# A change to a kernel

A Trainium2 kernel in raw Bass. Each change is traced through the code before it is run; then its result is given, and at the end why.

## The inputs

From the reference program:

~~~python
kernel_name = 'mk_adj_preln_d1_adj_r2_0ad647'
_drawn_inputs = setup_inputs
def setup_inputs(seed: int=0):
    np.random.seed(seed)
    _w = jnp.asarray
    def _rec_inputs():
        import jax
        import jax.numpy as jnp
        _gk = jax.random.key(seed)
        x = 7.22e-05 + 1 * jax.random.normal(jax.random.fold_in(_gk, 1), (64, 128, 1024), jnp.float32)
        _a = jax.random.bernoulli(jax.random.fold_in(_gk, 2), 0.0625, (128, 128))
        _a = jnp.logical_or(_a, jnp.swapaxes(_a, -1, -2))
        _a = jnp.logical_or(_a, jnp.eye(128, dtype=bool))
        _af = _a.astype(jnp.float32)
        _af = _af * jax.random.uniform(jax.random.fold_in(_gk, 3), (128, 128), jnp.float32, 0.05, 0.27663)
        adj = _af
        return (x, adj)
    x, adj = _rec_inputs()
    def _L0_gnn_setup():
        import jax, jax.numpy as jnp
        import numpy as np
        N, B, T = (1024, 16, 128)
        key = jax.random.key(seed)
        k1, k2, k3, k4 = jax.random.split(key, 4)
        x = jax.random.normal(k1, (B, T, N), dtype=jnp.float32)
        weight = jax.random.normal(k2, (T, T), dtype=jnp.float32) * (1.0 / np.sqrt(T))
        bias = jax.random.normal(k3, (T,), dtype=jnp.float32) * 0.01
        u = jax.random.uniform(k4, (N * N, 2), dtype=jnp.float32, minval=1e-06, maxval=1.0 - 1e-06)
        gumbel = -jnp.log(-jnp.log(u))
        return {'x': x, 'weight': weight, 'bias': bias, 'gumbel': gumbel}
    _L0_gnn_all = _L0_gnn_setup()
    _L0_gnn_in = {k: v for k, v in _L0_gnn_all.items() if k in ('bias', 'gumbel')}
    del _L0_gnn_all
    return {'x': x, 'adj': adj, 'L0_gnn_bias': _L0_gnn_in['bias'], 'L0_gnn_gumbel': _L0_gnn_in['gumbel']}
def setup_inputs(seed=0):
    import zlib
    import numpy as np
    out = dict(_drawn_inputs(seed))
    spreads = {}
    factors = {'L0_gnn_bias': 8.0, 'L0_gnn_gumbel': 12.466}
    for name, (base, spread) in spreads.items():
        noise = np.random.default_rng([zlib.crc32(name.encode()), seed]).standard_normal(out[name].shape)
        drawn = base * np.exp(spread * noise) if base else spread * noise
        out[name] = jnp.asarray(drawn.astype(out[name].dtype))
    for name, factor in factors.items():
        out[name] = (out[name] * factor).astype(out[name].dtype)
    return out
~~~

## The kernel

This version passes the check below. Parts that the changes do not touch are left out, as marked.

~~~python
from contextlib import ExitStack
import concourse.bass as bass
from concourse import mybir
FP32 = mybir.dt.float32
BF16 = mybir.dt.bfloat16
FP16 = mybir.dt.float16
ALU = mybir.AluOpType
ACT = mybir.ActivationFunctionType
AX_X = mybir.AxisListType.X
def gnn_kernel(nc, x, weight, bias, gumbel, out):
    B, T, N = x.shape
    C = N // 128
    HALF = 512
    QUARTER = 256
    PAIRS = B // 2
    EPS = 1e-5
    GROUP = 4
    ROUNDS = PAIRS // GROUP
    KEPT = 2 * ROUNDS
    XPAIRS = 8
    FOURS = XPAIRS // 2
    HPAIRS = 4
    LATE = 2
    QUADS = PAIRS // 2
    SPILLED = [0, 2] + list(range(GROUP, PAIRS - GROUP, GROUP))
    AHEAD = [1, 3]
    LATE_PAIRS = [PAIRS - 2, PAIRS - 1]
    ORDER = (LATE_PAIRS + AHEAD + SPILLED
# ... lines 29 to 39 stand in the diff
    gum = gumbel.rearrange("(c p d) k -> c p (d k)", c=C, p=128)
    bias_col = bias.rearrange("(p a) -> p a", a=1)
    ctx = ExitStack()
    with ctx:
        def sb(name, shape, dt=FP32):
            return ctx.enter_context(nc.sbuf_tensor(name, shape, dt))
        def sem(name):
            return ctx.enter_context(nc.semaphore(name))
        ident = sb("ident", [128, 128])
        identb = sb("identb", [128, 128], BF16)
        identh = sb("identh", [128, 128], FP16)
        ones = sb("ones", [128, 128])
        w_sb = sb("w_sb", [128, T])
# ... lines 53 to 59 left out
        node = sb("node", [128, 10, C])
        dmax = sb("dmax", [128, 4])
        main = sb("main", [128, 27136])
# ... lines 63 to 65 left out
        xin = view(main, 0, XPAIRS * 2 * N).rearrange("p (s b n) -> p s b n", s=XPAIRS, b=2)
        h1 = view(main, 16 * N, HPAIRS * 2 * N).rearrange("p (s b n) -> p s b n", s=HPAIRS, b=2)
        dmax_diag = view(main, 26 * N + QUARTER, 128)
        early = view(main, 12 * N, 2 * N).rearrange("p (s k n) -> p s k n", s=2, k=4)
        hsum = view(main, 24 * N, N)
        wide = view(main, 25 * N, N)
        columns = hsum
        kept = view(bmem, 0, KEPT * N).rearrange("p (k n) -> p k n", k=KEPT)
        above = view(bmem, 0, C * N).rearrange("p (c n) -> p c n", c=C)
        graph = above
        adj = view(main, 4 * N, 4 * N).bitcast(BF16).rearrange("p (c n) -> p c n", c=C)
        nmask = view(main, 8 * N, 4 * N).bitcast(BF16).rearrange("p (c n) -> p c n", c=C)
        GSLOTS = 4
        gin = view(bmem, 16 * N + HALF, GSLOTS * 2 * N).rearrange("p (s n k) -> p s n k", s=GSLOTS, k=2)
        right = view(main, 12 * N, 2 * N).bitcast(FP16)
        KC = C // 2
        FROM = [max(i + 1, KC) for i in range(C)]
        RIGHT = [128 * sum(C - FROM[j] for j in range(i)) for i in range(C)]
        factor = view(main, 0, 8 * N).rearrange("p (s b n) -> p s b n", s=2, b=4)
        xres = view(main, 8 * N, XSLOTS * 2 * N).rearrange("p (s b n) -> p s b n", s=XSLOTS, b=2)
        hbuf = view(main, 14 * N, HSLOTS * N).rearrange("p (s n) -> p s n", s=HSLOTS)
        sum1 = view(main, 17 * N, N).rearrange("p (b n) -> p b n", b=2)
        sum2 = view(main, 18 * N, N).rearrange("p (b n) -> p b n", b=2)
        ring = view(main, 19 * N, RING * N).rearrange("p (s k n) -> p s k n", s=RING, k=4)
        u_keep = view(main, 22 * N, 7 * QUARTER)
# ... lines 91 to 97 stand in the diff
        def rows_cols(tile, i, j):
            return tile[:, 2 * i:2 * i + 2, QUARTER * j:QUARTER * (j + 1)]
        def blocks(tile):
            return {(i, j): rows_cols(tile, i, j) for i in range(2) for j in range(2)}
        def extra(k, n):
            return view(bmem, 8 * N + k * HALF, n * HALF)
        def four_rows(k):
            return extra(k, 4).rearrange("p (c n) -> p c n", c=KC)
        B11, B21 = blocks(graph[:, 0:KC, 0:HALF]), blocks(graph[:, KC:C, 0:HALF])
        B12, B22 = blocks(graph[:, 0:KC, HALF:N]), blocks(graph[:, KC:C, HALF:N])
# ... lines 108 to 117 left out
        def a_block(quad, i, j):
            return factor[:, quad % 2, 2 * i:2 * i + 2, HALF * j:HALF * (j + 1)]
# ... lines 120 to 123 left out
        def sums_of(quad, slot):
            n = 7 * quad + slot
            home = early[:, EARLY.index(n)] if n in EARLY else ring[:, n % RING]
            return tuple(home[:, k, :] for k in range(4))
        XBANK, YBANK, ZBANK, WBANK = 0, 3, 6, 7
        ON_Y = (False, False, True, True, False, True, False)
        FRESH = (0, 4)
        def piece(slot, b):
            if b == 3:
                return ps[:, ZBANK, QUARTER * ON_Y[slot]:QUARTER * ON_Y[slot] + QUARTER]
            return ps[:, (YBANK if ON_Y[slot] else XBANK) + b, :]
        def done(quad, slot, b):
            return 28 * quad + 4 * slot + b + 1
        def result(quad, i, j):
            at = (2 * quad + i) % XSLOTS
            return xres[:, at, :, HALF * j:HALF * (j + 1)]
# ... lines 140 to 178 left out
        s_sym = sem("s_sym")
        s_nm = sem("s_nm")
        s_cnt = sem("s_cnt")
        s_pmax = sem("s_pmax")
        s_gmax = sem("s_gmax")
        s_every = sem("s_every")
        s_maxed = sem("s_maxed")
        s_com = sem("s_com")
        s_right = sem("s_right")
# ... lines 188 to 202 stand in the diff
        s_relu = sem("s_relu")
        s_chunk = sem("s_chunk")
        s_weighed = sem("s_weighed")
        s_outer = sem("s_outer")
        s_comb = sem("s_comb")
        s_prod = sem("s_prod")
        s_zero = sem("s_zero")
        s_ycopy = sem("s_ycopy")
        s_ukeep = sem("s_ukeep")
        s_vkeep = sem("s_vkeep")
        s_first2 = sem("s_first2")
# ... lines 214 to 219 left out
        s_st = [sem(f"s_st{k}") for k in range(XSLOTS)]
        block = ctx.enter_context(nc.Block())
        def wait(eng, s, value):
            if not isinstance(value, int) or value > 0:
                eng.wait_ge(s, value)
# ... lines 225 to 232 left out
                body(r)
        def blk(j):
            return slice(128 * j, 128 * j + 128)
        def half(j):
            return slice(HALF * j, HALF * j + HALF)
        def squares(i, c0, c1):
            return bank((0, 2, 6, 4, 0, 2, 4, 0)[i], 2)[:, c0:c1]
        def first_col(i):
            return 0 if i < KC else 128 * i
# ... lines 242 to 251 stand in the diff
                sp.wait_ge(s_kept, 2 * g + 2)
                sp.dma_start(spill[g, :, :], kept[:, 2 * g:2 * g + 2, :].rearrange("p k n -> p (k n)")
                             ).then_inc(s_spill[g], 16)
            for p in range(PAIRS):
                if p >= XPAIRS:
                    sp.wait_ge(s_h, 2 * (p - XPAIRS) + 2)
                if p < SINGLE:
                    sp.dma_start(xin[:, p, 0, :], x[2 * p, :, :]).then_inc(s_x_first[p], 16)
                    sp.dma_start(xin[:, p, 1, :], x[2 * p + 1, :, :]).then_inc(s_x[p], 16)
                    if p == SINGLE - 1:
                        sp.dma_start(w_sb[:, :], weight).then_inc(s_in, 16)
                        sp.dma_start(bias_sb[:, :], bias_col).then_inc(s_in, 16)
                else:
                    sp.dma_start(xin[:, p % XPAIRS, :, :], x[2 * p:2 * p + 2, :, :].rearrange("b t n -> t b n")
                                 ).then_inc(s_x[p % XPAIRS], 16)
            def load_gumbel(i):
                sp.dma_start(gin[:, i % GSLOTS, :, :].rearrange("p n k -> p (n k)"), gum[i, :, :]
                             ).then_inc(s_g[i % GSLOTS], 16)
            for i in range(0, GSLOTS, 2):
                load_gumbel(i)
                load_gumbel(i + 1)
                spill_group(i)
                spill_group(i + 1)
            for i in range(GSLOTS, C):
                sp.wait_ge(s_above, i - GSLOTS + 1)
                load_gumbel(i)
            for g in range(GSLOTS, KEPT // 2):
                spill_group(g)
            def load_h(j):
                if j >= HSLOTS:
                    sp.wait_ge(s_chunk, 2 * (j - HSLOTS) + 2)
                sp.dma_start(hbuf[:, j % HSLOTS, :], x[STREAM[j], :, :]).then_inc(s_hload[j % HSLOTS], 16)
            def load_res(i):
                if i >= XSLOTS:
                    sp.wait_ge(s_st[i % XSLOTS], 16 * (i // XSLOTS))
                sp.dma_start(xres[:, i % XSLOTS, :, :],
                             x[2 * ORDER[i]:2 * ORDER[i] + 2, :, :].rearrange("b t n -> t b n")
                             ).then_inc(s_res[i % XSLOTS], 16)
            def columns_of(tile, b0, b1, j):
                return tile[b0:b1, :, half(j)].rearrange("b t n -> t b n")
            def store_last():
                i, quad = PAIRS - 1, QUADS - 1
                to = out[2 * ORDER[i]:2 * ORDER[i] + 2, :, :]
                sp.wait_ge(s_low, 16 * quad + 16)
                sp.dma_start(columns_of(to, 0, 2, 1), result(quad, 1, 1)).then_inc(s_st[i % XSLOTS], 16)
                sp.wait_ge(s_end, 6)
                sp.dma_start(columns_of(to, 0, 1, 0), result(quad, 1, 0)[:, 0:1, :]).then_inc(s_st[i % XSLOTS], 16)
                sp.wait_ge(s_end, 8)
                sp.dma_start(columns_of(to, 1, 2, 0), result(quad, 1, 0)[:, 1:2, :]).then_inc(s_st[i % XSLOTS], 16)
            def store(i):
                quad = i // 2
                if i % 2:
                    sp.wait_ge(s_low, 16 * quad + 16)
                else:
                    sp.wait_ge(s_pool, 8 * quad + 8)
                sp.dma_start(out[2 * ORDER[i]:2 * ORDER[i] + 2, :, :].rearrange("b t n -> t b n"),
                             xres[:, i % XSLOTS, :, :]).then_inc(s_st[i % XSLOTS], 16)
            sp.wait_ge(s_sum, 2)
            for j in range(HSLOTS):
                load_h(j)
            sp.wait_ge(s_bits, 1)
            load_res(0)
# ... lines 314 to 339 stand in the diff
            store(PAIRS - 2)
            store_last()
            for k in range(XSLOTS):
                sp.wait_ge(s_st[k], 16 * (len(range(k, PAIRS, XSLOTS)) + (2 if k == (PAIRS - 1) % XSLOTS else 0)))
        @block.gpsimd
        def _(pool):
            pool.memset(ones[:, :], 1.0).then_inc(s_const, 1)
            pool.memset(eps_sb[:, :], EPS / 4).then_inc(s_const, 1)
            pool.memset(hsum[:, :], 0.0).then_inc(s_const, 1)
            pool.wait_ge(s_const, 3)
# ... lines 350 to 354 left out
            def add_even(r):
                for k in range(XPAIRS):
                    pair = r * XPAIRS + k
                    pool.wait_ge(s_h, pair * 2 + 1)
                    wait(pool, s_even, pair)
                    pool.tensor_tensor(hsum[:, :], hsum[:, :], h1[:, k % HPAIRS, 0, :], ALU.add).then_inc(s_even, 1)
            rounds(pool, PAIRS // XPAIRS, add_even)
            pool.wait_ge(s_unit, 2)
            for i in range(GSLOTS, C):
                pool.wait_ge(s_spill[i // 2], 16)
# ... lines 365 to 371 stand in the diff
                pool.tensor_tensor(wide[:, :], graph[:, 0, :] if i == 1 else wide[:, :], graph[:, i, :], ALU.add
                                   ).then_inc(s_colsum, 1)
            def add(out_, in_, count):
                pool.tensor_tensor(out_, out_, in_, ALU.add).then_inc(s_pool, 1)
                return count + 1
            def finish_here(quad, j):
                y = result(quad, 0, j)
                n = 8 * quad + 4 * j
                if n:
                    pool.wait_ge(s_pool, n)
                pool.wait_ge(s_first2, 4 * quad + 2 * j + 2)
# ... lines 383 to 390 left out
            for quad in range(QUADS):
# ... lines 392 to 394 left out
        def _(act):
            act.wait_ge(s_const, 2)
            act.activation(dmax[:, 3:4], eps_sb[:, :], ACT.Sqrt)
            def std(g, turn, b0=0, b1=4):
                act.wait_ge(s_mv, turn + 1)
                act.activation(half_std[:, g % 2, b0:b1], mv[:, g % 2, b0:b1, 1], ACT.Sqrt, bias=eps_sb[:, :],
                               scale=0.25).then_inc(s_std, 1)
            def relu(k, pair, four, both_of=(0, 1)):
                act.wait_ge(s_row, four + 1)
                wait(act, s_even, pair - HPAIRS + 1)
                wait(act, s_odd, pair - HPAIRS + 1)
# ... lines 406 to 409 left out
            def first(r):
                start = isinstance(r, int) and r == 0
                end = isinstance(r, int) and r > 0
                for g in range(FOURS):
# ... lines 414 to 425 left out
                    elif not start and g % 2 == 0:
                        keep(r * 2 + g // 2, 0)
                        keep(r * 2 + g // 2, 1)
            def keep(g, b):
                n = g * 2 + b
                act.wait_ge(s_hw, n + 1)
                act.activation(kept[:, bass.ds(n, 1), :], bank(2 + 2 * b, 2).rearrange("p (a n) -> p a n", a=1),
                               ACT.Copy).then_inc(s_kept, 1)
# ... lines 434 to 438 left out
            for f in range(2):
                act.wait_ge(s_sum, f + 1)
                act.activation(wide[:, half(f)], hsum[:, half(f)], ACT.Square, scale=1.0 / B).then_inc(s_sq, 1)
            def keep_late(n, first_bank):
                act.wait_ge(s_late_hw, n + 1)
                act.activation(factor[:, 0, n, :], bank(first_bank, 2), ACT.Copy).then_inc(s_late, 1)
            keep_late(0, 2)
            act.wait_ge(s_guard, 1)
            act.activation(node[:, 1, :], node[:, 0, :], ACT.Sqrt).then_inc(s_root, 1)
            keep_late(1, 4)
            keep_late(2, 0)
            def relu_of(j):
                at, n = j % HSLOTS, STREAM[j]
                act.wait_ge(s_hload[at], 16 * (j // HSLOTS + 1))
                act.activation(hbuf[:, at, :], hbuf[:, at, :], ACT.Relu, bias=shift[:, n:n + 1],
                               scale=rstd[:, n:n + 1]).then_inc(s_relu, 1)
            keep_late(3, 0)
            def count(i):
# ... lines 457 to 459 left out
                act.activation(hsum[:, :], nmask[:, i, :], ACT.Copy, accum_out=node[:, 6, i:i + 1]
# ... lines 461 to 463 left out
            def square_right(i):
                if i < C - 1:
                    act.wait_ge(s_right, i + 1)
                act.activation(squares(i, first_col(i), N), squares(i, first_col(i), N), ACT.Square).then_inc(s_csq, 1)
            def square_left(i, j0, j1):
                act.wait_ge(s_left, i - KC + 1)
                act.activation(squares(i, 128 * j0, 128 * j1), turned(i)[:, 128 * j0:128 * j1], ACT.Square
                               ).then_inc(s_lsq, 1)
            for i in range(C):
                act.wait_ge(s_com, i + 1)
                if i < C - 1:
                    act.activation(right[:, RIGHT[i]:RIGHT[i + 1]], squares(i, 128 * FROM[i], N), ACT.Copy
                                   ).then_inc(s_right, 1)
                if i == C - 1:
                    square_left(i, 0, KC)
                    square_left(i, KC, i)
                elif i >= KC:
                    square_left(i, 0, i)
                square_right(i)
            relu_of(0)
            relu_of(1)
            act.wait_ge(s_guard, 2)
            act.activation(node[:, 1, :], node[:, 0, :], ACT.Sqrt).then_inc(s_root, 1)
            def move(to, from_, bias, s):
                if bias:
                    act.activation(to[:, 0:QUARTER], from_[:, 0:QUARTER], ACT.Identity, bias=bias_sb[:, :])
                    act.activation(to[:, QUARTER:HALF], from_[:, QUARTER:HALF], ACT.Copy).then_inc(s, 1)
# ... lines 491 to 504 stand in the diff
                act.wait_ge(s_rep, 3 + f)
                act.activation(columns[:, half(f)], ps[:, 1 + f, :], ACT.Copy).then_inc(s_repc, 1)
            weigh(0, AFTER)
            def copy_y(quad, b):
                act.wait_ge(s_prod, done(quad, 0, b))
                if quad == 0:
                    act.wait_ge(s_bits, 1)
                elif b:
                    act.wait_ge(s_fin, 8 * quad - 8 + (8, 6, 5)[b - 1])
                else:
                    act.wait_ge(s_first2, 4 * quad)
                move(piece(2, b), piece(0, b), False, s_ycopy)
            def keep_first_two(quad, slot, before):
                act.wait_ge(s_prod, done(quad, slot, 0))
                if before > 0:
                    act.wait_ge(s_pool, before)
                source = piece(slot, 0)
                act.activation(first_two[:, 0:QUARTER], source[:, 0:QUARTER], ACT.Identity, bias=bias_sb[:, :]
                               ).then_inc(s_first2, 1)
                act.activation(first_two[:, QUARTER:HALF], source[:, QUARTER:HALF], ACT.Copy).then_inc(s_first2, 1)
            def keep_bank(quad, slot, b, to, before, s):
                act.wait_ge(s_prod, done(quad, slot, b))
                if b == 0 and before > 0:
                    act.wait_ge(s_low, before)
# ... lines 529 to 534 stand in the diff
                weigh(quad, (1, 1))
                keep_first_two(quad, 1, 8 * quad)
                weigh(quad, (1, 3))
                for b in range(4):
                    keep_bank(quad, 2, b, u_keep, 16 * quad, s_ukeep)
                    weigh(quad, (2, b))
                for b in range(4):
                    keep_bank(quad, 3, b, v_keep, 16 * quad - 8, s_vkeep)
                    weigh(quad, (3, b))
                weigh(quad, (4, 1))
# ... lines 545 to 548 left out
        def _(dve):
# ... lines 550 to 553 left out
            def aggregate(g, b0=0, b1=4):
                for b in range(b0, b1):
                    last = dve.bn_aggr(mv[:, g % 2, b, :], stats[:, g % 2, b, :])
                last.then_inc(s_mv, 1)
            def invert(g, turn, b0=0, b1=4):
                half, _, _, inv, *_ = rows(g, b0, b1)
                dve.wait_ge(s_std, turn + 1)
                dve.reciprocal(inv, half).then_inc(s_inv, 1)
            def quotient(g, turn, b0=0, b1=4):
                _, quot, _, inv, _, var = rows(g, b0, b1)
                dve.wait_ge(s_inv, turn + 1)
                dve.scalar_tensor_tensor(out=quot, in0=var, scalar=EPS, in1=inv, op0=ALU.add, op1=ALU.mult
                                         ).then_inc(s_quot, 1)
            def newton(g, turn, b0=0, b1=4):
                half, quot, std_, *_ = rows(g, b0, b1)
                dve.wait_ge(s_quot, turn + 1)
                dve.scalar_tensor_tensor(out=std_, in0=quot, scalar=0.25, in1=half, op0=ALU.mult, op1=ALU.add
                                         ).then_inc(s_newton, 1)
            def batches(turn, b0, b1):
                if b0:
                    return slice(B - 4 + b0, B - 4 + b1)
                return slice(turn * 4, turn * 4 + b1) if isinstance(turn, int) else bass.ds(turn * 4, 4)
            def set_rstd(g, turn, b0=0, b1=4):
                dve.wait_ge(s_newton, turn + 1)
                _, _, std_, again, *_ = rows(g, b0, b1)
                dve.reciprocal(rstd[:, batches(turn, b0, b1)], std_).then_inc(s_rstd, 1)
                dve.reciprocal(again, std_).then_inc(s_rstd, 1)
            def set_shift(g, turn, b0=0, b1=4):
                _, _, _, again, mean, _ = rows(g, b0, b1)
                dve.wait_ge(s_rstd, turn * 2 + 2)
                dve.scalar_tensor_tensor(out=shift[:, batches(turn, b0, b1)], in0=mean, scalar=-1.0, in1=again,
                                         op0=ALU.mult, op1=ALU.mult).then_inc(s_row, 1)
            def whole_chain(g, turn, b0=0, b1=4):
                invert(g, turn, b0, b1)
                quotient(g, turn, b0, b1)
                newton(g, turn, b0, b1)
                set_rstd(g, turn, b0, b1)
                set_shift(g, turn, b0, b1)
            def first(r):
                start = isinstance(r, int) and r == 0
                end = isinstance(r, int) and r > 0
                for g in range(FOURS):
# ... lines 596 to 598 left out
                    def long_step(c):
# ... lines 600 to 602 left out
                        elif f == b == 0:
                            dve.wait_ge(s_x[k], (r + 1) * 16)
                        return dve.bn_stats(stats[:, g % 2, c // 2, 6 * f:6 * f + 6], xin[:, k, b, half(f)])
                    if at_once:
# ... lines 607 to 610 left out
                        for c in range(1, 7):
# ... lines 612 to 616 left out
                            elif end and g == FOURS - 1 and c == 3:
# ... lines 618 to 649 left out
            def step(ins):
                chain[0] += 1
                ins.then_inc(s_dve, 1)
                dve.wait_ge(s_dve, chain[0])
            def inverse_root(n, scale):
                dve.wait_ge(s_root, n)
                step(dve.reciprocal(node[:, 2, :], node[:, 1, :]))
                step(dve.tensor_tensor(node[:, 3, :], node[:, 2, :], node[:, 2, :], ALU.mult))
                step(dve.tensor_tensor(node[:, 4, :], node[:, 3, :], node[:, 0, :], ALU.mult))
                step(dve.tensor_scalar(node[:, 3, :], node[:, 4, :], -0.5, 1.5, ALU.mult, ALU.add))
                step(dve.scalar_tensor_tensor(out=node[:, 5, :], in0=node[:, 3, :], scalar=scale, in1=node[:, 2, :],
                                              op0=ALU.mult, op1=ALU.mult))
            def diagonal():
                for j in range(C):
                    dve.tensor_scalar(wide[:, blk(j)], ident[:, :], node[:, 5, j:j + 1], None, ALU.mult
                                      ).then_inc(s_diag, 1)
            def threshold(i):
                dve.wait_ge(s_spill[i // 2], 16)
# ... lines 668 to 672 left out
            for f in range(2):
                dve.wait_ge(s_last_half if f == 0 else s_odd, PAIRS if f else 1)
                dve.tensor_tensor(hsum[:, half(f)], ps[:, f, :], hsum[:, half(f)], ALU.add).then_inc(s_sum, 1)
# ... lines 676 to 678 left out
            dve.tensor_scalar(node[:, 0, :], ps[:, 6, 0:C], 1e-24, None, ALU.max).then_inc(s_guard, 1)
            inverse_root(1, 1.0 / B)
            diagonal()
            for f in range(2):
                dve.wait_ge(s_rep, f + 1)
                dve.tensor_tensor(hsum[:, half(f)], ps[:, 6 + f, :], hsum[:, half(f)], ALU.mult).then_inc(s_unit, 1)
            threshold(3)
            def ready(quad, whole, j):
                if quad == 0:
# ... lines 688 to 695 stand in the diff
                dve.tensor_tensor(sum1, a21, a22, ALU.add).then_inc(s_outer, 1)
                dve.tensor_tensor(a21, a11, a21, ALU.subtract).then_inc(s_outer, 1)
                dve.wait_ge(s_outer, 4 * quad + 1)
                dve.tensor_tensor(sum2, sum1, a11, ALU.subtract).then_inc(s_outer, 1)
            def outer_last(quad):
                dve.wait_ge(s_prod, done(quad, 2, 3))
                dve.tensor_tensor(sum2, a_block(quad, 0, 1), sum2, ALU.subtract).then_inc(s_outer, 1)
            def inner_sum(quad, slot, k):
                n = 7 * quad + slot
                q = stationary(quad, slot)
                s1, s2, s3, s4 = sums_of(quad, slot)
                if k == 0:
                    if n >= RING and n not in EARLY:
                        dve.wait_ge(s_prod, 4 * (n - RING) + 4)
                    if slot < 2:
                        ready(quad, False, slot)
                    elif slot in (2, 4):
                        dve.wait_ge(s_outer, 4 * quad + 3)
                    elif slot == 5:
                        dve.wait_ge(s_outer, 4 * quad + 4)
                    dve.tensor_tensor(s1, q[1, 0], q[1, 1], ALU.add).then_inc(s_comb, 1)
                elif k == 1:
                    dve.tensor_tensor(s3, q[0, 0], q[1, 0], ALU.subtract).then_inc(s_comb, 1)
                elif k == 2:
# ... lines 720 to 724 left out
            def inner_sums(quad, slot):
                for k in range(4):
                    inner_sum(quad, slot, k)
            for i in range(C):
# ... lines 729 to 733 left out
                dve.tensor_tensor(adj[:, i, :], bank(PSUM3[i % 3], 2), above[:, i, :], ALU.is_gt).then_inc(s_adj, 1)
            dve.wait_ge(s_late_hw, 2 * LATE)
            for i in range(C):
                dve.wait_ge(s_tr, i + 1)
                dve.tensor_tensor(nmask[:, i, :], ps[:, 4 + i % 2, :].bitcast(BF16), adj[:, i, :], ALU.max
                                  ).then_inc(s_sym, 1)
                dve.wait_ge(s_sym, i + 1)
                dve.tensor_tensor(nmask[:, i, blk(i)], nmask[:, i, blk(i)], identb[:, :], ALU.max).then_inc(s_nm, 1)
                inner_sum(0, i // 4, i % 4)
            outer_sums(0)
            dve.wait_ge(s_cnt, C)
            dve.reduce_max(dmax[:, 0:1], node[:, 6, :], AX_X).then_inc(s_pmax, 1)
            dve.wait_ge(s_pmax, 1)
            dve.tensor_scalar(dmax_diag[:, :], ident[:, :], dmax[:, 0:1], None, ALU.mult).then_inc(s_gmax, 1)
            for i in range(C):
                for f in range(1 if i < C - 1 else 2):
                    cols = slice(0, N) if i < C - 1 else half(f)
                    if i >= KC:
# ... lines 752 to 769 stand in the diff
            dve.wait_ge(s_col, 2)
# ... lines 771 to 777 stand in the diff
            diagonal()
            dve.wait_ge(s_bits, 1)
            dve.memset(piece(0, 3), 0.0).then_inc(s_zero, 1)
            dve.wait_ge(s_rows, 1)
            made = [0]
            def scaled(i, f):
                dve.scalar_tensor_tensor(out=graph[:, i, half(f)], in0=graph[:, i, half(f)],
                                         scalar=node[:, 9, i:i + 1], in1=columns[:, half(f)],
                                         op0=ALU.mult, op1=ALU.mult).then_inc(s_scaled, 1)
# ... lines 787 to 801 left out
            for i in range(KC):
                scaled(i, 0)
            for g in range(GSLOTS, KEPT // 2):
                dve.wait_ge(s_spill[g], 16)
            inner_of(0)
            for i in range(KC, C):
# ... lines 808 to 820 left out
            def prepare(slot):
                if slot == 3:
                    inner_of(3)
                elif slot == 4:
# ... lines 825 to 828 left out
                elif slot == 5:
                    inner_of(5)
                elif slot == 6:
# ... lines 832 to 835 left out
            def finish(quad, j):
# ... lines 837 to 839 left out
                dve.wait_ge(s_res[2 * quad % XSLOTS], 16 * (2 * quad // XSLOTS + 1))
                dve.wait_ge(s_prod, done(quad, slot, 3))
# ... lines 842 to 854 left out
            def add_kept(quad, slot, to, copied, s):
                for b in range(4):
                    at = to[:, HALF * b:HALF * b + (QUARTER if b == 3 else HALF)]
                    dve.wait_ge(copied, 4 * quad + b + 1)
                    dve.wait_ge(s_prod, done(quad, slot, b))
                    dve.tensor_tensor(at, piece(slot, b), at, ALU.add).then_inc(s, 1)
            def finish_kept(quad, j, kept_, made, n):
# ... lines 862 to 867 left out
                dve.wait_ge(s_res[(2 * quad + 1) % XSLOTS], 16 * ((2 * quad + 1) // XSLOTS + 1))
# ... lines 869 to 879 left out
            def finish_last():
                quad = QUADS - 1
# ... lines 882 to 887 left out
                dve.wait_ge(s_prod, done(quad, 6, 0))
# ... lines 889 to 894 left out
                dve.wait_ge(s_prod, done(quad, 6, 1))
                dve.wait_ge(s_end, 4)
                add(y[:, :, QUARTER:HALF], twice(five))
                dve.wait_ge(s_prod, done(quad, 6, 2))
# ... lines 899 to 901 left out
                dve.wait_ge(s_prod, done(quad, 6, 3))
                dve.wait_ge(s_end, 7)
                add(y[:, 1, 0:QUARTER], piece(6, 3))
            for quad in range(QUADS):
                if quad:
                    outer_sums(quad)
                    inner_sums(quad, 2)
# ... lines 909 to 911 left out
                if quad:
                    inner_sums(quad, 3)
# ... lines 914 to 916 left out
                if quad:
                    inner_sums(quad, 4)
# ... lines 919 to 921 left out
                inner_sums(quad, 5)
                if quad == 0:
                    prepare(6)
                inner_sums(quad, 6)
                if quad == QUADS - 1:
                    finish_kept(quad, 0, u_keep, s_ukeep, 16 * quad)
                add_kept(quad, 4, v_keep, s_vkeep, s_g22)
                if quad + 1 < QUADS:
                    inner_sums(quad + 1, 0)
                finish_kept(quad, 1, v_keep, s_g22, 16 * quad + (0 if quad + 1 < QUADS else 8))
                finish(quad, 1)
                if quad + 1 < QUADS:
# ... lines 934 to 936 left out
                    inner_sums(quad + 1, 1)
            finish_last()
        @block.tensor
        def _(pe):
            pe.wait_ge(s_const, 6)
            pe.wait_ge(s_in, 32)
            def times_weight(h, first_bank):
                for c in range(C):
                    last = pe.matmul(ps[:, first_bank + c // 4, blk(c % 4)], h[:, blk(c)], w_sb[:, :],
                                     start=True, stop=True)
                return last
# ... lines 948 to 950 left out
            def first(r):
                start = isinstance(r, int) and r == 0
                end = isinstance(r, int) and r > 0
                def keep_product(k, b, n):
                    n = n if start else r * 4 + 2 + n
                    wait(pe, s_kept, n - 1)
                    times_weight(h1[:, k % HPAIRS, b, :], 2 + 2 * b).then_inc(s_hw, 1)
                for k in range(XPAIRS):
                    pair = r * XPAIRS + k
                    pe.wait_ge(s_h, pair * 2 + 2)
                    for f in range(2):
                        last = pe.matmul(ps[:, f, :], ident[:, :], h1[:, k % HPAIRS, 1, half(f)],
                                         start=start and k == 0, stop=True, skip_group_check=True)
                        if end and k == XPAIRS - 1 and f == 0:
                            last.then_inc(s_last_half, 1)
                    last.then_inc(s_odd, 1)
# ... lines 967 to 969 left out
                    elif start and k in (3, 5):
                        keep_product(k - 1, 0, k - 1)
                        keep_product(k - 1, 1, k)
                    elif not start and k < 2:
                        keep_product(0, k, k)
                    elif not start and not end and k in (4, 5):
                        keep_product(4, k - 4, k - 2)
                    elif end and k == XPAIRS - 2:
                        pe.wait_ge(s_kept, KEPT)
                        late_times_weight(0, 2)
            rounds_to_last(pe, PAIRS // XPAIRS, first)
            def column_sums(b):
                for j in range(C):
                    if j % KC == 0:
                        pe.wait_ge(s_sq, j // KC + 1)
                    last = pe.matmul(ps[:, b, j:j + 1], wide[:, blk(j)], ones[:, 0:1], start=True, stop=True)
                last.then_inc(s_col, 1)
            def replicate(first_bank, before):
                for j in range(C):
                    pe.wait_ge(s_diag, before + j + 1)
                    last = pe.matmul(ps[:, first_bank + j // 4, blk(j % 4)], ones[:, :], wide[:, blk(j)],
                                     start=True, stop=True)
                    if j % 4 == 3:
                        last.then_inc(s_rep, 1)
# ... lines 994 to 997 left out
            for i in range(C):
# ... lines 999 to 1002 left out
                for f in range(2):
                    if i == 0:
                        pe.wait_ge(s_unit, f + 1)
                    last = pe.matmul(ps[:, PSUM3[i % 3] + f, :], hsum[:, blk(i)], hsum[:, half(f)],
                                     start=True, stop=True)
                last.then_inc(s_dot, 1)
# ... lines 1009 to 1011 left out
            def transposes(i):
                if i >= 2:
                    pe.wait_ge(s_sym, i - 1)
                for j in range(C):
                    last = pe.transpose(ps[:, 4 + i % 2, :].bitcast(BF16)[:, blk(j)], adj[:, j, blk(i)], identb[:, :])
                last.then_inc(s_tr, 1)
            def common(i, k):
                for f in range(2):
                    cols = slice(max(first_col(i), HALF * f), HALF * (f + 1))
                    if cols.start < cols.stop:
                        last = pe.matmul(squares(i, cols.start, cols.stop), nmask[:, k, blk(i)], nmask[:, k, cols],
                                         start=k == 0, stop=k == C - 1)
                if k == C - 1:
                    last.then_inc(s_com, 1)
            def left(i):
                if i >= KC + 2:
                    pe.wait_ge(s_lsq, i - KC - 1)
                else:
                    pe.wait_ge(s_edge, 3)
                pe.wait_ge(s_right, i)
                for j in range(i):
                    at = RIGHT[j] + 128 * (i - FROM[j])
                    last = pe.transpose(turned(i)[:, blk(j)], right[:, at:at + 128], identh[:, :])
                last.then_inc(s_left, 1)
# ... lines 1036 to 1050 left out
            full(3)
            pe.wait_ge(s_edge, 1)
            full(4)
            pe.wait_ge(s_edge, 2)
            full(5)
            left(4)
            left(5)
            pe.wait_ge(s_edge, 4)
            full(6)
            left(6)
# ... lines 1061 to 1077 stand in the diff
            pe.wait_ge(s_maxed, 1)
            for b in range(YBANK + 1, WBANK):
# ... lines 1080 to 1095 stand in the diff
            weigh(0, AFTER)
            pe.wait_ge(s_repc, 2)
            def free(quad, slot, b):
                if b == 3:
                    if slot == 0:
                        pe.wait_ge(s_zero, 2 * quad + 1)
                    elif slot == 1:
                        pe.wait_ge(s_ycopy, 4 * quad + 4)
                    elif slot == 2:
                        pe.wait_ge(s_zero, 2 * quad + 2)
                    elif slot == 3:
                        pe.wait_ge(s_ukeep, 4 * quad + 4)
                    elif slot == 4:
                        pe.wait_ge(s_vkeep, 4 * quad + 4)
                    elif slot == 5:
                        pe.wait_ge(s_g22, 4 * quad + 4)
                    elif slot == 6:
                        pe.wait_ge(s_fin, 8 * quad + 5)
# ... lines 1114 to 1119 stand in the diff
                    pe.wait_ge(s_ukeep, 4 * quad + b + 1)
# ... lines 1121 to 1126 stand in the diff
                    pe.wait_ge(s_vkeep, 4 * quad + b + 1)
                elif slot == 6:
                    pe.wait_ge(s_g22, 4 * quad + b + 1)
            for quad in range(QUADS):
                for slot in range(7):
                    n = 7 * quad + slot
                    q = stationary(quad, slot)
                    s1, s2, s3, s4 = sums_of(quad, slot)
                    moving = MOVING[slot]
                    t1, t2, t3, t4 = inner[slot]
# ... lines 1137 to 1139 left out
                    for b, parts in enumerate((((q[0, 0], moving[0, 0]), (s2, t2)),
# ... lines 1141 to 1144 left out
                        for e, (left_, right_) in enumerate(parts):
                            for c in range(2):
                                last = pe.matmul(piece(slot, b)[:, QUARTER * e:QUARTER * (e + 1)], left_[:, blk(c)],
                                                 right_[:, c, :], start=slot in FRESH and b < 3 and e == c == 0,
                                                 stop=c == 1, skip_group_check=True)
                        last.then_inc(s_prod, 1)
                        weigh(quad, (slot, b))
_INS = ["x", "adj", "L0_gnn_bias", "L0_gnn_gumbel"]
def kernel(**inputs):
# ... lines 1154 to 1159 left out
    for name in _INS:
        a = _np.ascontiguousarray(inputs[name])
        arrays[f"in_{name}"] = a
        args.append(nc.dram_tensor(f"in_{name}", a.shape, _mybir.dt.from_np(a.dtype), kind="ExternalInput").ap())
    shape = arrays["in_x"].shape
    args.append(nc.dram_tensor("out_0", shape, FP32, kind="ExternalOutput").ap())
# ... lines 1166 to 1168 left out
~~~

## The check

Each version is built for the chip and then run in the instruction-level simulator with its race detector on. The run must end, and the outputs must be finite and agree with the reference within bounds. A version can fail by a data race, a semaphore race, a deadlock, NaN or inf, wrong values, a read of memory that it has not written, or a refusal by the build. The simulator fills memory that was never written with NaN and refuses most reads of bytes that still belong to an earlier tile. The race detector takes semaphore waits and drains, with what follows from them, as order. Queue order serves between TensorE's matmuls and transposes, except in the row-tile case below; on another engine it does not order a compute instruction's write after an earlier compute instruction's read, whatever the distance. It also counts as data races, when nothing orders them, two engines on one PSUM bank and 32-partition quadrant, reads included; two matmuls from different row tiles of one tiling mode into one bank and quadrant; and two Pool instructions in which different Q7 cores both read or both write the same 16 partitions, the cores being counted from each operand's start partition. A wait on an engine's compute instruction covers its earlier compute instructions. Most reads of SBUF or PSUM bytes last written under another tensor's name are refused, padding included.

## Change 1, to the kernel above

~~~diff
--- before.py
+++ after.py
@@ -29,11 +29,14 @@
              + [p for p in range(PAIRS) if p not in LATE_PAIRS + AHEAD + SPILLED])
     LOADED = range(2, 2 + len(SPILLED) // 2)
     WEIGHED = [1, *range(2 + len(SPILLED) // 2, QUADS)]
-    TURN = {quad: turn for turn, quad in enumerate(WEIGHED)}
+    EXTRA = WEIGHED[1]
     STREAM = [2 * p + b for quad in WEIGHED for p in ORDER[2 * quad:2 * quad + 2] for b in range(2)]
     BEFORE, AFTER = (-1, 0), (-1, 1)
-    FIRST_CHUNKS = (BEFORE, AFTER, AFTER, AFTER, (1, 3), (1, 3), (1, 3), (1, 3))
+    FIRST_CHUNKS = (BEFORE,) * 2 + (AFTER,) * 4 + ((1, 3),) * 6
     CHUNKS = ((0, 1), (1, 1), (2, 1), (3, 1), (3, 3), (4, 1), (5, 1), (6, 1))
+    PLACES = {quad: FIRST_CHUNKS if quad == 0 else CHUNKS[::2] if quad + 1 == EXTRA else CHUNKS
+              for quad in range(QUADS - 1) if quad + 1 in WEIGHED}
+    FIRST_OF = {quad: sum(len(PLACES[q]) for q in PLACES if q < quad) for quad in PLACES}
     HSLOTS = 3
     XSLOTS = 3
     RING = 3
@@ -91,7 +94,7 @@
         v_keep = view(main, 22 * N + 7 * QUARTER, 7 * QUARTER)
         first_two = view(main, 22 * N + 14 * QUARTER, HALF)
         both = view(main, 22 * N + 16 * QUARTER, QUARTER)
-        spill = nc.dram_tensor("spill", [KEPT // 2, 128, 2 * N], FP32)
+        spill = nc.dram_tensor("spill", [KEPT // 2 + 1, 128, 2 * N], FP32)
         ps = ctx.enter_context(nc.psum_tensor("ps", [128, 8, HALF], FP32))
         def bank(k, n=1):
             return ps[:, k:k + n, :].rearrange("p k n -> p (k n)")
@@ -188,15 +191,15 @@
         s_left = sem("s_left")
         s_csq = sem("s_csq")
         s_lsq = sem("s_lsq")
-        s_mask = sem("s_mask")
         s_edge = sem("s_edge")
+        s_some = sem("s_some")
         s_colsum = sem("s_colsum")
         s_rows = sem("s_rows")
         s_repc = sem("s_repc")
         s_bits = sem("s_bits")
         s_scaled = sem("s_scaled")
         s_inner = sem("s_inner")
-        s_spill = [sem(f"s_spill{k}") for k in range(KEPT // 2)]
+        s_spill = [sem(f"s_spill{k}") for k in range(KEPT // 2 + 1)]
         s_back = sem("s_back")
         s_res = [sem(f"s_res{k}") for k in range(XSLOTS)]
         s_hload = [sem(f"s_hload{k}") for k in range(HSLOTS)]
@@ -242,10 +245,13 @@
         def turned(i):
             return ps[:, 6 + i % 2, :].bitcast(FP16)
         PSUM3 = (6, 2, 4)
-        def chunks(quad):
-            if quad + 1 not in WEIGHED:
-                return ()
-            return CHUNKS if quad else FIRST_CHUNKS
+        def chunk_home(quad, k):
+            nth, h = k // 2, half(k % 2)
+            if quad == 0 and k >= 8:
+                return xres[:, XSLOTS - 1, nth - 4, h]
+            return factor[:, (quad + 1) % 2, nth + (2 if quad + 1 == EXTRA else 0), h]
+        def chunk_bank(quad, k):
+            return XBANK if quad == 0 and k % 2 else WBANK
         @block.sync
         def _(sp):
             def spill_group(g):
@@ -314,26 +320,29 @@
             load_res(1)
             for quad in range(QUADS):
                 if quad == 1:
-                    sp.wait_ge(s_prod, done(0, 4, 3))
+                    sp.wait_ge(s_weighed, len(PLACES[0]))
+                    sp.dma_start(spill[KEPT // 2, :, :], xres[:, XSLOTS - 1, :, :].rearrange("p b n -> p (b n)")
+                                 ).then_inc(s_spill[KEPT // 2], 16)
+                    sp.wait_ge(s_spill[KEPT // 2], 16)
                     load_res(2)
-                if quad + 1 in LOADED:
+                if quad + 1 in LOADED or quad + 1 == EXTRA:
                     sp.wait_ge(s_prod, 28 * quad)
-                    for k in range(2):
+                    for k in range(2 if quad + 1 in LOADED else 1):
                         g = 2 * (quad + 1 - LOADED[0]) + k
                         sp.wait_ge(s_spill[g], 16)
                         sp.dma_start(factor[:, (quad + 1) % 2, 2 * k:2 * k + 2, :].rearrange("p b n -> p (b n)"),
                                      spill[g, :, :]).then_inc(s_back, 16)
                 if quad:
                     store(2 * quad - 2)
-                turn = TURN.get(quad + 1, 0)
-                if turn:
-                    load_h(4 * turn + 2)
+                now = FIRST_OF[quad] // 2 if quad in PLACES else 0
+                if now:
+                    load_h(now + 2)
                 if quad:
                     store(2 * quad - 1)
                     load_res(2 * quad + 1)
-                for m in range(3):
-                    j = 4 * turn + 3 + m
-                    if quad + 1 in WEIGHED and j < len(STREAM):
+                for m in range(len(PLACES[quad]) // 2 if quad in PLACES else 1):
+                    j = now + 3 + m
+                    if quad in PLACES and j < len(STREAM) and not (m == len(PLACES[quad]) // 2 - 1):
                         load_h(j)
                     if m == 0 and quad and quad + 1 < QUADS:
                         load_res(2 * quad + 2)
@@ -365,7 +374,7 @@
                 pool.wait_ge(s_g[i % GSLOTS], 32)
                 pool.tensor_tensor(above[:, i, :], gin[:, i % GSLOTS, :, 1], gin[:, i % GSLOTS, :, 0], ALU.subtract
                                    ).then_inc(s_above2, 1)
-            for i in range(1, C - 3):
+            for i in range(1, C - 2):
                 pool.wait_ge(s_edge, i + 1)
                 if i > 1:
                     pool.wait_ge(s_colsum, i - 1)
@@ -491,14 +500,13 @@
                 else:
                     act.activation(to, from_, ACT.Copy).then_inc(s, 1)
             def weigh(quad, at):
-                for k, place in enumerate(chunks(quad)):
+                for k, place in enumerate(PLACES.get(quad, ())):
                     if place == at:
-                        n = 8 * TURN[quad + 1] + k
+                        n = FIRST_OF[quad] + k
                         act.wait_ge(s_chunk, n + 1)
-                        act.activation(factor[:, (quad + 1) % 2, k // 2, half(k % 2)], ps[:, WBANK, :], ACT.Copy
-                                       ).then_inc(s_weighed, 1)
+                        act.activation(chunk_home(quad, k), ps[:, chunk_bank(quad, k), :], ACT.Copy).then_inc(s_weighed, 1)
                         j = n // 2 + 2
-                        if k % 2 and j < len(STREAM):
+                        if k % 2 and j < len(STREAM) and not (quad == 0 and k > 8):
                             relu_of(j)
             weigh(0, BEFORE)
             for f in range(2):
@@ -529,6 +537,9 @@
                 width = QUARTER if b == 3 else HALF
                 move(to[:, HALF * b:HALF * b + width], piece(slot, b), b == 0, s)
             for quad in range(QUADS):
+                if quad == 1:
+                    relu_of(len(PLACES[0]) // 2)
+                    relu_of(len(PLACES[0]) // 2 + 1)
                 for b in range(4):
                     copy_y(quad, b)
                     weigh(quad, (0, b))
@@ -688,8 +699,12 @@
                     dve.wait_ge(s_late, 2 * LATE if whole else LATE)
                 elif quad in LOADED:
                     dve.wait_ge(s_back, 32 * (quad + 1 - LOADED[0]))
+                elif quad == EXTRA:
+                    dve.wait_ge(s_back, 32 * len(LOADED) + 16)
+                    if whole:
+                        dve.wait_ge(s_weighed, FIRST_OF[quad - 1] + 4)
                 else:
-                    dve.wait_ge(s_weighed, 8 * TURN[quad] + (8 if whole else 3 + j))
+                    dve.wait_ge(s_weighed, FIRST_OF[quad - 1] + (8 if whole else 3 + j))
             def outer_sums(quad):
                 a11, a21, a22 = (a_block(quad, i, j) for i, j in ((0, 0), (1, 0), (1, 1)))
                 ready(quad, True, 0)
@@ -752,18 +767,14 @@
                         dve.wait_ge(s_lsq, i - KC + 1 + f)
                     if i < C - 1 or f:
                         dve.wait_ge(s_csq, i + 1)
-                        diag = squares(i, 128 * i, 128 * i + 128)
-                        own = adj[:, i, blk(i)]
-                        dve.scalar_tensor_tensor(out=own, in0=diag, scalar=1.0, in1=own, op0=ALU.is_gt,
-                                                 op1=ALU.mult).then_inc(s_mask, 1)
-                        dve.wait_ge(s_mask, i + 1)
                     dve.tensor_tensor(graph[:, i, cols], squares(i, cols.start, cols.stop), adj[:, i, cols], ALU.mult
                                       ).then_inc(s_edge, 1)
+            dve.tensor_scalar(node[:, 8, :], node[:, 6, :], 1.0, None, ALU.is_gt).then_inc(s_some, 1)
+            inner_sums(0, 2)
             dve.wait_ge(s_every, 1)
             dve.reduce_max(dmax[:, 1:2], ps[:, ZBANK, 0:128], AX_X).then_inc(s_maxed, 1)
             dve.wait_ge(s_maxed, 1)
             step(dve.reciprocal(dmax[:, 2:3], dmax[:, 1:2]))
-            inner_sums(0, 2)
             dve.wait_ge(s_left, KC)
             inner_sums(0, 3)
             inner_sums(0, 4)
@@ -771,7 +782,9 @@
             degrees = bank(2, 2).rearrange("p (c n) -> p c n", c=C)
             step(dve.tensor_scalar(node[:, 7, :], degrees[:, :, 0], dmax[:, 2:3], None, ALU.mult))
             dve.tensor_scalar(node[:, 0, :], node[:, 7, :], 1e-6, None, ALU.max).then_inc(s_guard, 1)
-            step(dve.tensor_scalar(node[:, 8, :], node[:, 7, :], 0.0, None, ALU.is_gt))
+            dve.wait_ge(s_some, 1)
+            step(dve.scalar_tensor_tensor(out=node[:, 8, :], in0=node[:, 7, :], scalar=0.0, in1=node[:, 8, :],
+                                          op0=ALU.is_gt, op1=ALU.mult))
             inverse_root(2, 1.0)
             step(dve.tensor_tensor(node[:, 5, :], node[:, 5, :], node[:, 8, :], ALU.mult))
             dve.tensor_scalar(node[:, 9, :], node[:, 5, :], dmax[:, 2:3], None, ALU.mult).then_inc(s_rows, 1)
@@ -1061,17 +1074,17 @@
             pe.wait_ge(s_edge, 5)
             full(7)
             left(7)
-            for part, source in enumerate((graph[:, C - 3, :], graph[:, C - 2, :], wide[:, :], graph[:, C - 1, :])):
-                if part < 2:
-                    pe.wait_ge(s_edge, C - 2 + part)
+            for part, source in enumerate((graph[:, C - 2, :], graph[:, C - 1, :], wide[:, :])):
+                if part == 0:
+                    pe.wait_ge(s_edge, C - 1)
                 elif part == 2:
-                    pe.wait_ge(s_colsum, C - 4)
+                    pe.wait_ge(s_colsum, C - 3)
                 for j in range(C):
-                    if part == 3:
+                    if part == 1:
                         pe.wait_ge(s_edge, C + j // KC)
                     last = pe.matmul(ps[:, 2 + j // KC, blk(j % KC)], source[:, blk(j)], ones[:, :],
                                      start=part == j % KC == 0, stop=True, skip_group_check=True)
-                if part == 1:
+                if part == 0:
                     pe.wait_ge(s_gmax, 1)
                     pe.matmul(ps[:, ZBANK, 0:128], ones[:, :], dmax_diag[:, :], start=True, stop=True).then_inc(s_every, 1)
             last.then_inc(s_col, 1)
@@ -1080,16 +1093,18 @@
                 last = pe.matmul(ps[:, b, :], identb[:, :], nmask[:, 0, half(0)], start=True, stop=True)
             last.then_inc(s_bits, 1)
             def weigh(quad, at):
-                for k, place in enumerate(chunks(quad)):
+                for k, place in enumerate(PLACES.get(quad, ())):
                     if place == at:
-                        n = 8 * TURN[quad + 1] + k
+                        n = FIRST_OF[quad] + k
                         j = n // 2
                         pe.wait_ge(s_relu, j + 1)
-                        if n:
-                            pe.wait_ge(s_weighed, n)
+                        wait(pe, s_weighed, n - 1 if quad == 0 else n)
+                        if place == (1, 3) and quad == 0:
+                            pe.wait_ge(s_first2, 2)
                         for c in range(KC):
-                            last = pe.matmul(ps[:, WBANK, blk(c)], hbuf[:, j % HSLOTS, blk(KC * (k % 2) + c)],
-                                             w_sb[:, :], start=True, stop=True)
+                            last = pe.matmul(ps[:, chunk_bank(quad, k), blk(c)],
+                                             hbuf[:, j % HSLOTS, blk(KC * (k % 2) + c)], w_sb[:, :],
+                                             start=True, stop=True)
                         last.then_inc(s_chunk, 1)
             weigh(0, BEFORE)
             replicate(1, C)
@@ -1114,6 +1129,8 @@
                 elif slot == 0:
                     if quad:
                         pe.wait_ge(s_g21, 4 * quad - 4 + b + 1)
+                    elif b == 0:
+                        pe.wait_ge(s_weighed, FIRST_CHUNKS.index((1, 3)))
                 elif slot in (1, 2):
                     pe.wait_ge(s_ycopy, 4 * quad + b + 1)
                 elif slot == 3:
@@ -1121,6 +1138,8 @@
                 elif slot == 4:
                     if b == 0:
                         pe.wait_ge(s_first2, 4 * quad + 2)
+                        if quad == 0:
+                            pe.wait_ge(s_weighed, len(FIRST_CHUNKS))
                     else:
                         pe.wait_ge(s_fin, 8 * quad + (4, 2)[b - 1])
                 elif slot == 5:
~~~

### Trace

**Step 1. The hunks in order.**
- Constants: TURN goes. EXTRA, a 12-entry FIRST_CHUNKS, PLACES and FIRST_OF arrive.
- `spill` and `s_spill` gain one entry. `s_mask` goes and `s_some` comes.
- `chunk_home` and `chunk_bank`: some chunks go to `xres[:, XSLOTS - 1]`, and odd chunks of quad 0 go to bank 0.
- Sync: at quad 1 the wait `s_prod >= done(0, 4, 3)` becomes a wait on `s_weighed`, a spill store and its wait. Reload and `load_h` counts change.
- Pool: `wide` sums rows 0 to 5.
- ACT: `weigh` writes through `chunk_home`; two `relu_of` calls open quad 1.
- DVE: `ready` gets an EXTRA arm; the diagonal mask becomes a factor in `node[:, 8]`; `inner_sums(0, 2)` moves earlier.
- PE: three degree parts instead of four; `weigh` on two banks; new waits in `free`.

**Step 2. Constants.** x is (64, 128, 1024), so B=64, N=1024, C=8, PAIRS=32, QUADS=16, KEPT=16. SPILLED has 8 pairs, LOADED is 2..5, WEIGHED is 1, 6..15, and EXTRA=6. PLACES holds quad 0 (12), quad 5 (4) and quads 6..14 (8 each): 88 in all, equal to two halves of the 44 STREAM batches. FIRST_OF is 0, 12, 16, 24, ..., 80. The counts agree.

**Step 3. Do the h loads and relus match?** Sync loads 0,1,2 first, then 3..7 in quad 0 (m=5 skipped). Quad 5 has now=6, so it loads 8 and 9. Quad 6 has now=8 and loads 10 to 13. Quad 14 has now=40 and loads 42 and 43, and 44 is cut by `j < len(STREAM)`. ACT relus 0 and 1, then 2..5 at k=1,3,5,7, then 6 and 7 at quad 1, then 8 and 9 in quad 5. Chunk 12 waits `s_relu >= 7`, which relu 6 gives. `load_h(7)` waits `s_chunk >= 10`, the last read of its slot. Order and counts hold.

**Step 4. Do two chunk banks collide with pieces in quad 0?** Chunk n waits `s_weighed >= n - 1`, so chunk n-2 of the same bank has been copied out. Slot 0, b=0 on bank 0 waits `s_weighed >= 6`, the index of the first (1, 3). Chunks at (1, 3) wait `s_first2 >= 2`, after ACT has read `piece(1, 0)`. Slot 4, b=0 waits `s_weighed >= 12`. Bank 0 is covered in the printed lines.

**Step 5. Degree sums.** Pool adds rows 1..5 and raises `s_colsum` to 5 = C-3, the value part 2 waits for. Part 0 reads row 6 after `s_edge >= 7`; part 1 reads row 7 after `s_edge >= 8` and 9. `start` holds only in part 0 at j=0 and 4, once for each of banks 2 and 3; the Trainium skill's PSUM page says `first_mm` clears the whole bank's bits, so later columns overwrite first and then add. `squares(5)` in banks 2 and 3 was read for edge 6. Consistent.

**Step 6. The removed mask.** A diagonal square above 1 means that row's neighbour count exceeds 1; `node[:, 8]` now tests `node[:, 6] > 1` and multiplies into `node[:, 5]`. `s_some` is waited before its read. Row scale and column scale both come from `node[:, 5]`, so an isolated row is still zeroed.

**Step 7. Where do chunks 8..11 of quad 0 land?** `chunk_home(0, 8)` gives `xres[:, 2, 0, 0:512]`; chunk 11 gives `xres[:, 2, 1, 512:1024]`. `xres` starts at 8N of `main` with 2N per slot, so slot 2 is 12N to 14N. `early = view(main, 12 * N, 2 * N)` is exactly the same bytes. Is `early` free by then?

The line defining EARLY is left out, but printed lines fix it. DVE runs `inner_sums(0, 3)` and `inner_sums(0, 4)` before `degrees`. A slot n >= RING outside EARLY would first wait `s_prod >= 4 * (n - 3) + 4`, that is 4 or 8. PE can raise `s_prod` only after the scaling of `graph`, which comes later on DVE. Hence 3 and 4 must both be in EARLY, and `early` has two homes: 12N..13N and 13N..14N. The wait `s_left >= KC` before them fits, since `right` occupies those bytes too.

So the sums of slots 3 and 4 of quad 0 live in `xres` slot 2 until PE finishes slot 4. That was the purpose of the removed `sp.wait_ge(s_prod, done(0, 4, 3))`.

**Step 8. Is the ACT overwrite ordered?** ACT at (1, 3) writes chunks 8..11 there, after PE's chunks, hence after `s_guard` and the DVE sums. PE slot 3 waits `s_ukeep`, raised by ACT's `keep_bank(0, 2, b)` later on the same queue. A wait on a compute instruction covers that engine's earlier compute instructions, so the order is DVE sums, ACT chunks, PE read. PE slot 3 then takes weighted chunk values as s1..s4. No race arises in this pair, but quad 0's products are wrong and finite.

**Step 9. Is the DMA into slot 2 ordered?** On the sync queue, quad 1 now reads:
`sp.wait_ge(s_weighed, len(PLACES[0]))`, the spill store, `sp.wait_ge(s_spill[KEPT // 2], 16)`, `load_res(2)`.
`s_weighed` reaches 12 when ACT finishes the chunks at (1, 3). The preceding sync work in quad 0 is `load_h(3..7)`, whose largest wait is `s_chunk >= 10`. `load_res(2)` has i=2 < XSLOTS, so it adds no wait. It writes 12N..14N by DMA.

PE reads the same bytes as stationary operands in slot 3 and slot 4 of quad 0. Does anything order those reads before the DMA? No `s_prod` wait remains between them on sync. The reverse? Slot 3 waits `s_ukeep`, slot 4 waits `s_first2` and `s_weighed >= 12`; neither covers `s_res[2]`. The DMA write and the PE reads are unordered on every schedule, so this is a data race.

**Step 10. Remaining places.** Quad 5's reload uses g=8 with `s_spill[8]`, into `factor[:, 0, 0:2]`, after `s_prod >= 140`; `s_back` reaches 32*4+16 = 144, the value `ready` asks. EXTRA's four chunks fill `factor[:, 0, 2:4]`, gated by FIRST_OF[5]+4 = 16. The two sides do not overlap, and nothing earlier than step 9 appears.

**Step 11. Weighing.** Two faults share one cause, slot 2 of `xres` overlapping `early` while slots 3 and 4 of quad 0 still need it. The ACT overwrite gives wrong values, visible only in the comparison at the end. The `load_res(2)` write against PE's reads is unordered whatever the timing and is met during the run. The forecast is a data race first, with wrong values behind it.

Verdict before the run: it fails with a data race (chance of passing: 4 in 100).

### Result

The version failed with a data race.

~~~text
RaceCondition: Single-core race (core 0)
WRITE(main) without proper synchronization with prior op READ(main) which is PE instruction #567, but this WRITE is only synchronized with PE instructions through #550. The current op is SDMA packets on HWDGE queue of SP (qSPDynamicHW) engines 0,1,2,3,4,5,6,7,8,9,10,11,12,13,14,15 (#64 on engine 0).
Prior Instruction I-5649 :  PE Matmult out=[dt.float32@ps_set+1792:[[4096, 128], [1, 256]]] in=[dt.float32@bmem_set+18944:[[25088, 128], [1, 256]], dt.float32@main_set+12544:[[27136, 128], [1, 128]]] start_tensor_calc=False stop_tensor_calc=False tile_size=(128, 128) tile_position=(0, 0) 
Current Instruction I-161 :  SP DMACopy wait:S[s_spill8]>=16 out=[dt.float32@main_set+12288:[[27136, 128], [1024, 2], [1, 1024]]] in=[dt.float32@in_x_set+262144:[[1024, 128], [131072, 2], [1, 1024]]] queue=qSPDynamicHW mode=Copy oob_is_err=True cce_op=AluOpType.bypass single_packet=False ant_dge_precooked=True  update:S[s_res2]+=16
~~~

## Trying a fix

Step 9 found it: the `DMACopy` from SP after `s_spill8` is `load_res(2)`, and PE #567 reads `main` column 12544, `early` of slot 3. Covered PE work ends at #550. Chunks 8 to 11 must follow slot 4, which also cures step 8's overwrite.

~~~diff
--- before.py
+++ after.py
@@ -33,5 +33,5 @@
     STREAM = [2 * p + b for quad in WEIGHED for p in ORDER[2 * quad:2 * quad + 2] for b in range(2)]
     BEFORE, AFTER = (-1, 0), (-1, 1)
-    FIRST_CHUNKS = (BEFORE,) * 2 + (AFTER,) * 4 + ((1, 3),) * 6
+    FIRST_CHUNKS = (BEFORE,) * 2 + (AFTER,) * 4 + ((1, 3),) * 2 + ((6, 1),) * 4
     CHUNKS = ((0, 1), (1, 1), (2, 1), (3, 1), (3, 3), (4, 1), (5, 1), (6, 1))
     PLACES = {quad: FIRST_CHUNKS if quad == 0 else CHUNKS[::2] if quad + 1 == EXTRA else CHUNKS
@@ -252,5 +252,5 @@
             return factor[:, (quad + 1) % 2, nth + (2 if quad + 1 == EXTRA else 0), h]
         def chunk_bank(quad, k):
-            return XBANK if quad == 0 and k % 2 else WBANK
+            return XBANK if quad == 0 and k < 8 and k % 2 else WBANK
         @block.sync
         def _(sp):
@@ -1099,5 +1099,5 @@
                         j = n // 2
                         pe.wait_ge(s_relu, j + 1)
-                        wait(pe, s_weighed, n - 1 if quad == 0 else n)
+                        wait(pe, s_weighed, n - 1 if quad == 0 and k < 8 else n)
                         if place == (1, 3) and quad == 0:
                             pe.wait_ge(s_first2, 2)
@@ -1140,5 +1140,5 @@
                         pe.wait_ge(s_first2, 4 * quad + 2)
                         if quad == 0:
-                            pe.wait_ge(s_weighed, len(FIRST_CHUNKS))
+                            pe.wait_ge(s_weighed, FIRST_CHUNKS.index((6, 1)))
                     else:
                         pe.wait_ge(s_fin, 8 * quad + (4, 2)[b - 1])
~~~

At `(6, 1)` each chunk's `s_chunk` covers all slot 3 and 4 reads, so both the ACT copies and, through `s_weighed` at 12, the DMA follow them. Chunks 8 to 11 use only `WBANK` and wait for `n` copies; slot 4 waits for 8. Counts stay at 12 and 88. The risk is a deadlock through left-out ACT or Pool lines, or a fault that the race hid; `(6, 1)` already serves later quads, which makes a deadlock unlikely. Chance of passing: 82 in 100.

The patched version passed the check.

The patched version passed, so the race on `early` is gone and step 8's overwrite no longer shows in the values; it was not run on a chip. The patch cures both. "Chunks 8 to 11 must follow slot 4" is too strong for the overwrite: a home outside `early` would cure that too. `load_res(2)` would then still need a wait that covers slot 4's reads, such as the removed one on `s_prod`. Given up are the bank alternation of these four chunks and their early place. That ACT weighs at `(6, 1)` rests on left-out lines.

## Why change 1 failed

The Trainium skill's architecture page says that engines synchronize only through semaphores. Before the change `sp.wait_ge(s_prod, done(0, 4, 3))`, that is `s_prod >= 20`, stood in front of `load_res(2)` and protected the sums.

A chip would be harmed: the DMA may replace operands still to be read, and by the code ACT overwrites them in any case (not run). For that second fault, order is not enough: a value must stay until its last reader.

The trace in hindsight. Step 9 decided it, resting on step 7's overlap. Step 7's claim that `s_prod` rises only after the scaling of `graph` leans on left-out lines, as EARLY itself does; the printed `pe.wait_ge(s_repc, 2)`, fed after DVE's second `diagonal()`, suffices for its conclusion. Step 8's second fault, ACT writing chunks over the sums of slots 3 and 4, was reached by no comparison; the patched version lacks it, since those chunks are now written after slot 4's reads. The failing run settled nothing about whether the degree sums or the mask give right values; the patched version keeps both hunks and passed with them, though no run tested either alone.

To carry over. When a change replaces the wait in front of a DMA into a buffer that aliases another view, list every remaining reader of those bytes under the other name and check that the new wait comes after the last of them. Do the same for any new producer writing there.
